# A change to a kernel

A Trainium2 kernel in raw Bass. Each change is traced through the code before it is run; then its result is given, and at the end why.

## The inputs

From the reference program:

~~~python
kernel_name = 'mk_recurrent_d4_jaxref_r8_e2b9bb'
~~~

The reference program's inputs, by name, type and shape:

~~~text
L0_attn_x: float32 [8, 256, 128]
L0_attn_qk_w: float32 [128, 256]
L0_attn_qk_b: float32 [256]
L0_attn_lepe_w: float32 [3, 128, 128]
L0_attn_lepe_b: float32 [128]
L0_ffn_in_proj_w: float32 [384, 128]
L0_ffn_in_proj_b: float32 [384]
L0_ffn_out_w: float32 [128, 128]
L0_ffn_out_b: float32 [128]
L0_ffn_ln1_g: float32 [128]
L0_ffn_ln1_b: float32 [128]
L0_ffn_router_w: float32 [8, 128]
L0_ffn_router_b: float32 [8]
L0_ffn_w1: float32 [8, 128, 128]
L0_ffn_b1: float32 [8, 128]
L0_ffn_w2: float32 [8, 128, 128]
L0_ffn_b2: float32 [8, 128]
L0_ffn_ln2_g: float32 [128]
L0_ffn_ln2_b: float32 [128]
L1_attn_ln_scale: float32 [128]
L1_attn_ln_bias: float32 [128]
L1_attn_W_hidden: float32 [128, 512]
L1_attn_b_hidden: float32 [512]
L1_attn_W_qk: float32 [128, 128]
L1_attn_b_qk: float32 [128]
L1_attn_os_weight: float32 [2, 128]
L1_attn_os_bias: float32 [2, 128]
L1_attn_W_out: float32 [256, 128]
L1_attn_b_out: float32 [128]
L1_ffn_Wr: float32 [128, 8]
L1_ffn_br: float32 [8]
L1_ffn_W1: float32 [8, 128, 512]
L1_ffn_b1: float32 [8, 512]
L1_ffn_W2: float32 [8, 512, 128]
L1_ffn_b2: float32 [8, 128]
L1_ffn_gamma: float32 [128]
L1_ffn_beta: float32 [128]
L1_ffn_token_mask: int32 [4, 256]
L2_attn_Wq: float32 [128, 128]
L2_attn_bq: float32 [128]
L2_attn_Wk: float32 [128, 128]
L2_attn_bk: float32 [128]
L2_attn_Wv: float32 [128, 128]
L2_attn_bv: float32 [128]
L2_ffn_wf: float32 [128, 128]
L2_ffn_uf: float32 [128, 128]
L2_ffn_bf: float32 [128]
L2_ffn_wi: float32 [128, 128]
L2_ffn_ui: float32 [128, 128]
L2_ffn_bi: float32 [128]
L2_ffn_wc: float32 [128, 128]
L2_ffn_uc: float32 [128, 128]
L2_ffn_bc: float32 [128]
L2_ffn_wo: float32 [128, 128]
L2_ffn_uo: float32 [128, 128]
L2_ffn_bo: float32 [128]
L2_ffn_in_c: float32 [128]
L3_attn_Wr: float32 [128, 2]
L3_attn_br: float32 [2]
L3_attn_step_bias: float32 [3]
L3_attn_ln1_g: float32 [128]
L3_attn_ln1_b: float32 [128]
L3_attn_ln2_g: float32 [128]
L3_attn_ln2_b: float32 [128]
L3_attn_ls1: float32 [128]
L3_attn_ls2: float32 [128]
L3_attn_Wqkv: float32 [128, 384]
L3_attn_Wout: float32 [128, 128]
L3_attn_Wgate: float32 [128, 128]
L3_attn_Win_ssm: float32 [128, 256]
L3_attn_conv_w: float32 [128, 1, 4]
L3_attn_conv_b: float32 [128]
L3_attn_Wout_ssm: float32 [128, 128]
L3_attn_Wg: float32 [128, 8]
L3_attn_W1: float32 [8, 128, 256]
L3_attn_W2: float32 [8, 256, 128]
L3_attn_W3: float32 [8, 128, 256]
L3_ffn_norm_scale: float32 [128]
L3_ffn_gate_w: float32 [128, 8]
L3_ffn_gate_b: float32 [8]
L3_ffn_mlp1_w: float32 [8, 128, 512]
L3_ffn_mlp1_b: float32 [8, 512]
L3_ffn_mlp2_w: float32 [8, 256, 128]
L3_ffn_mlp2_b: float32 [8, 128]
~~~

## The kernel

This version passes the check below. Parts that the changes do not touch are left out, as marked.

~~~python
import numpy as np
import concourse.bass as bass
from concourse import mybir
from concourse.alu_op_type import AluOpType as ALU
F32 = mybir.dt.float32
BF16 = mybir.dt.bfloat16
I32 = mybir.dt.int32
ACT = mybir.ActivationFunctionType
AX = mybir.AxisListType.X
P = 128
C = 128
NB, NS = 8, 256
NT = NB * NS // P
TOK = NB * NS
E = 8
# ... lines 16 to 18 left out
TILES = 40
# ... lines 20 to 24 left out
    def up(self):
        self.total[0] += 1
        return self.sem, self.step
    def at(self, k):
        return self.sem, (self.base + k + 1) * self.step
    def now(self):
        return self.sem, self.total[0] * self.step
# ... lines 32 to 40 left out
    for _ in range(idle):
        yield
    yield from lane
def take(lane, steps=1):
    for _ in range(steps):
        next(lane, None)
# ... lines 47 to 50 left out
def grow(ap, n):
    return ap.unsqueeze(1).broadcast_to((ap.shape[0], n, ap.shape[1]))
def grow_in(ap, n):
    return ap.unsqueeze(2).broadcast_to((ap.shape[0], ap.shape[1], n))
class Pack:
    def __init__(self, fields):
        self.at, n = {}, 0
# ... lines 58 to 63 left out
        return self
    def __getitem__(self, name):
        a, b = self.at[name]
# ... lines 67 to 73 stand in the diff
R0 = [("lepe_b", 128), ("out_b", 128), ("ln1_g", 128), ("ln1_b", 128),
      ("router_b", 8), ("b2", 1024)]
W1 = [("hidden", 512), ("qk", 128), ("out", 256), ("router", 8), ("ln_g", 1), ("ln_b", 1), ("qk_b", 1),
# ... lines 77 to 81 left out
W3 = [("q", 128), ("k", 128), ("v", 128), ("gate", 128), ("ssm", 256), ("ssm_out", 128), ("attn_out", 128),
# ... lines 83 to 117 left out
class Net:
    def __init__(self, nc, ins, out):
# ... lines 120 to 126 left out
        self.xn = sb("xn", [P, NT, C])
# ... lines 128 to 130 left out
        self.t1_ids = sb("t1", [P, NT, C + 2])
        self.t1 = self.t1_ids[:, :, 0:C]
# ... lines 133 to 135 left out
        w0, r0, w1, r1, w2, r2, w3, r3 = (Pack(f) for f in (W0, R0, W1, R1, W2, R2, W3, R3))
# ... lines 137 to 140 left out
        self.w3, self.r3 = w3.on(wts, 0), r3.on(wts, w3.width)
# ... lines 142 to 147 left out
        self.k8 = [sb(f"byexpert{i}", [P, NT, E]) for i in range(8)]
# ... lines 149 to 155 left out
        self.digits = sb("digits", [P, 8], I32)
# ... lines 157 to 171 left out
        self.rows = dt("rows", (TOK, C), F32, kind="Internal").ap()
        self.parts = [dt(f"{n}_parts", (3 * 8, NB, 16 * NS), BF16, kind="Internal").ap() for n in "qk"]
        self.D, self.A, self.G = self.sig("dve_step"), self.sig("act_step"), self.sig("pool_step")
    def sbuf(self, name, shape, dt=F32):
        return self.nc.alloc_sbuf_tensor(name, shape, dt)
    def sig(self, name, step=1):
        name = self.same.get(name, name)
        if name not in self.signals:
            self.signals[name] = ([0], self.nc.alloc_semaphore(f'{len(self.signals)}_{name}'))
        return Mark(*self.signals[name], step)
    def bank(self, i, n=512):
        return self.banks[:, i * 512:i * 512 + n]
# ... lines 184 to 195 left out
        self.D, self.A, self.G = n.D, n.A, n.G
# ... lines 197 to 222 left out
class Start(Stage):
# ... lines 224 to 229 left out
    def load(self, name, pack, rows=False):
        dst, src = pack.tensor[:, pack.start:pack.start + pack.width], self.n.ins[name]
        self.sync.dma_start(dst, src.broadcast_to((P, pack.width)) if rows else src).then_inc(*self.n.w_in[name].up())
    def sp(self):
# ... lines 234 to 241 left out
        clear = lambda i, tiles: sp.dma_start((n.ys if i == 1 else n.xs)[i].rearrange("(t p) c -> p t c", p=P),
                                              grow(n.zero[:, 0:C + (1, 0, 2, 1)[i]], tiles)).then_inc(*n.cleared[i].up())
# ... lines 244 to 287 left out
class Norm(Stage):
# ... lines 289 to 294 left out
        self.factors, self.rows_d, self.rows_a = n.sig("norm_factors"), n.sig("norm_rows_d"), n.sig("norm_rows_a")
# ... lines 296 to 301 left out
    def tile(self, t):
        for s in self.source(t):
            self.vector.wait_ge(*s)
    def dve(self):
        n, v, D, st = self.n, self.vector, self.D, self.n.stats
# ... lines 307 to 353 left out
    def pool(self):
        if self.gain is not None:
            g, G, d = self.gpsimd, self.G, self.dst[:, 11:NT, :]
# ... lines 357 to 362 left out
class Norms(Stage):
# ... lines 364 to 366 left out
    def setup(self):
        n = self.n
        self.factors, self.rows_d, self.rows_a = n.sig("norm_factors"), n.sig("norm_rows_d"), n.sig("norm_rows_a")
        self.variance, self.root = n.sig("norm_variance"), n.sig("norm_root")
        flat = [n.k8[i][:, 0:4, :].rearrange("p t e -> p (t e)") for i in (5, 6)]
# ... lines 372 to 392 left out
        n, v, D, st = self.n, self.vector, self.D, self.n.stats
# ... lines 394 to 432 left out
class Turn(Stage):
# ... lines 434 to 444 left out
        return self.out_a.at([p for p in range(4) if p not in self.by_dve].index(q))
    def pe(self):
# ... lines 447 to 449 left out
        for q in range(4):
            ps = n.bank(self.use_banks[q])
# ... lines 452 to 459 left out
    def shaped(self, q):
        d, ps = self.dst(q), self.n.bank(self.use_banks[q])
        return d, ps if len(d.shape) == 2 else ps.rearrange("p (b n) -> p b n", n=NS)
    def dve(self):
        v = self.vector
        for q in self.by_dve:
            d, ps = self.shaped(q)
# ... lines 467 to 471 left out
    def act(self):
        a = self.scalar
        for q in (p for p in range(4) if p not in self.by_dve):
            d, ps = self.shaped(q)
# ... lines 476 to 507 left out
class Router(Stage):
# ... lines 509 to 511 left out
        self.lg_mm, self.lg, self.top, self.asked, self.summed, self.placed, self.tiles, self.t_exp = (
            n.sig(f"route_{s}") for s in ("logits_mm", "logits", "top", "asked", "summed", "placed", "tiles", "exp"))
# ... lines 514 to 526 left out
        for _ in self.dve_top2_steps(lg):
            pass
    def dve_top2_steps(self, lg):
        n, v, D = self.n, self.vector, self.D
# ... lines 531 to 552 left out
        n, v, D, t = self.n, self.vector, self.D, self.n.v[9][:, :]
# ... lines 554 to 566 left out
    def pe_prefix(self, k, marks, bank):
        pe, ps = self.tensor, self.n.bank(bank)
        flat = marks[:, :, :].rearrange("p t e -> p (t e)")
# ... lines 570 to 572 left out
    def dve_prefix(self, k, out, bank):
        n, v, D, ps = self.n, self.vector, self.D, self.n.bank(bank)
        tot = n.k8[5][:, :, :].rearrange("p t e -> p (t e)")
        incl = n.k8[7][:, :, :].rearrange("p t e -> p (t e)")
# ... lines 577 to 580 left out
        v.tensor_tensor_scan(incl, self.c["scan_mask"], tot, 0.0, ALU.mult, ALU.add).then_inc(*D.up())
# ... lines 582 to 587 left out
        v, D, u = self.vector, self.D, self.n.k8[3][:, :, :]
# ... lines 589 to 592 left out
    def dve_slots(self, ohs, route, bank, pause=0):
        n, v, D = self.n, self.vector, self.D
# ... lines 595 to 598 left out
        for _ in range(pause):
            yield
        for _ in self.dve_place_steps(ohs, route, bank):
            pass
    def dve_place_steps(self, ohs, route, bank):
        n, v, D = self.n, self.vector, self.D
        idx, gates, expert_of = n.routes[route]
        at = n.k8[6][:, :, :]
# ... lines 607 to 615 left out
        v.tensor_tensor_scan(end, self.c["ones"][:, 0:E], rounded, 0.0, ALU.mult, ALU.add).then_inc(*D.up())
# ... lines 617 to 628 left out
                        self.c["tile_start"][0:1, :].unsqueeze(2).broadcast_to((1, TILES, E)), ALU.is_le).then_inc(*D.up())
# ... lines 630 to 636 left out
    def __init__(self, n, name, rows, table, route, fan, sources, limit=None, second=None, ids=None, pace=None, gates=None):
        self.ids, self.pace, self.gates = ids, pace, gates
        self.rows, self.table, self.route, self.fan, self.sources, self.limit = rows, table, route, fan, sources, limit
        self.second = second
        super().__init__(n)
        self.sent = n.sig(f"sent_{name}", 16)
# ... lines 643 to 654 left out
                g.tensor_copy(self.ids, self.c["row_id"]).then_inc(*self.G.up())
# ... lines 656 to 728 left out
        n, v, D = self.n, self.vector, self.D
# ... lines 730 to 739 left out
class GeluExperts(Stage):
    F, NF, TILES, RETURNS = 128, 1, 23, 16
    turn_banks, mid_bank, y_banks = (0, 1), 2, (6, 7)
    def __init__(self, n, xs, ys, sent, sources, weights1, weights2, b1, b2, gain, bias, route):
        self.xs, self.ys, self.sent, self.sources, self.w1, self.w2, self.route = xs, ys, sent, sources, weights1, weights2, route
# ... lines 745 to 753 left out
        cut = lambda first, k: [n.work[:, first + 128 * i:first + 128 * i + 128] for i in range(k)]
        self.rows = [n.work[:, (C + 1) * i:(C + 1) * (i + 1)] for i in range(4)]
        self.hT, self.wb, self.aT, self.yb = (cut(516 + 512 * i, k) for i, k in enumerate((4, 4, 4, self.RETURNS)))
    def returned(self, g):
        every = len(self.row_out)
        return self.row_out[g % every].at(4 * (g // every) + (3 if 4 * g + 4 <= self.TILES else 2))
# ... lines 760 to 778 left out
        pe, N, bank, tb, yb = self.tensor, self.TILES, self.n.bank, self.turn_banks, self.y_banks
# ... lines 780 to 864 left out
class FullExperts(Stage):
# ... lines 866 to 869 left out
    def setup(self):
# ... lines 871 to 875 left out
        w, flat = n.work, [a[:, :, :].rearrange("p t c -> p (t c)") for a in (n.g, n.t1_ids)]
        self.rows = [flat[k // NT][:, k % NT * 128:k % NT * 128 + 128] for k in range(20)]
# ... lines 878 to 887 left out
        at = 0
# ... lines 889 to 986 left out
class HeadsAttention(Stage):
    PROJ = (("k", 0), ("k", 1), ("q", 0), ("k", 2), ("k", 3), ("q", 1), ("q", 2), ("q", 3))
    def setup(self):
# ... lines 990 to 998 left out
        t1, g = (a[:, :, :].rearrange("p t c -> p (t c)") for a in (n.t1_ids, n.g))
# ... lines 1000 to 1006 left out
    def made(self, k):
        before = sum(self.pooled(i) for i in range(k))
# ... lines 1009 to 1020 left out
    def pe(self):
        n, pe, c, wq, bank = self.n, self.tensor, self.c, self.n.w0["qkv"], self.n.bank
# ... lines 1023 to 1035 left out
        for k in range(32):
            prod = self.prods[k % 6]
            pe.wait_ge(*self.made(k))
            if k < 16:
                t, sg = k // 2, k % 2
                for half in range(2):
                    ps = bank(2 + 2 * (t // 4) + half)[:, t % 4 * 128:t % 4 * 128 + 128]
# ... lines 1043 to 1067 left out
        n, v, D = self.n, self.vector, self.D
# ... lines 1069 to 1139 left out
        at = [3600]
# ... lines 1141 to 1154 left out
        n, pe, bank = self.n, self.tensor, self.n.bank
# ... lines 1156 to 1208 left out
        n, v, D, c = self.n, self.vector, self.D, self.c
# ... lines 1210 to 1307 left out
        n, v, D = self.n, self.vector, self.D
        heads = lambda a: a.rearrange("p (r h e) -> p r h e", r=4, e=16)
        rows = lambda a: a.rearrange("p (r c) -> p r c", c=C)
        for _ in range(4):
# ... lines 1312 to 1361 left out
        n, v, D = self.n, self.vector, self.D
# ... lines 1363 to 1377 left out
        self.sent = sent
        super().__init__(n)
    def dve(self):
        n, v, D = self.n, self.vector, self.D
# ... lines 1382 to 1391 left out
    def tile(self, t):
        n, v, D, four = self.n, self.vector, self.D, slice(t, t + 4)
        if t % 4 == 0:
            for s in self.source(t):
                v.wait_ge(*s)
            v.tensor_tensor(n.t1[:, four, :], n.t1[:, four, :], n.g[:, four, :], ALU.add).then_inc(*D.up())
            v.wait_ge(*D.now())
def layer0(n):
# ... lines 1400 to 1415 left out
    sent = Dispatch(n, "0", n.t1_ids[:, :, 0:C + 1], n.xs[0], 0, 1, [n.cleared[0].at(0), route.placed.at(0)], ids=n.t1_ids[:, :, C])
    features = LinearFeatures(n, route.asked.at(0))
    n.run(sent, features)
    experts = GeluExperts(n, n.xs[0], n.ys[0], sent.done(), [route.tiles.at(1), features.kv.at(3)], n.w0["w1"], n.w0["w2"], n.w0["b1"],
                          n.r0["b2"], n.w0["ln1_g"], n.w0["ln1_b"], 0)
    experts.turn_banks, experts.y_banks, experts.mid_bank = (2,), (6, 7), 3
    rows = LinearRows(n, features, conv)
# ... lines 1423 to 1429 left out
    gate = TurnedGate(n, norm.done, n.w0["ln2_g"], n.w0["ln2_b"])
# ... lines 1431 to 1542 left out
class RowMap(Stage):
    TILES = TOK * 5 // 4 // P
# ... lines 1545 to 1547 left out
    def setup(self):
        n, T = self.n, 2 * NT
        self.tiles, self.rows, self.slots, self.mm, self.made = (n.sig(f"map_{s}") for s in ("tiles", "rows", "slots", "mm", "made"))
        flat, t1 = n.work[:, 6656:8704], n.t1_ids[:, :, :].rearrange("p t c -> p (t c)")
# ... lines 1552 to 1554 left out
        self.both, self.flat = both, t1[:, 384:384 + T * self.TILES].bitcast(BF16)
# ... lines 1556 to 1576 left out
        n, v, D, T, N = self.n, self.vector, self.D, 2 * NT, self.TILES
# ... lines 1578 to 1605 left out
class Route1(Router):
# ... lines 1607 to 1666 left out
    def dve(self):
        n, v, D, c, CAP = self.n, self.vector, self.D, self.c, self.CAP
        idx, gates, _ = n.routes[0]
# ... lines 1670 to 1684 left out
        v.tensor_copy(n.digits[:, :], c["digits"]).then_inc(*D.up())
# ... lines 1686 to 1773 left out
class WeightedNorm(Norm):
# ... lines 1775 to 1777 left out
    def gate(self, i, t):
        return self.n.routes[0][1][:, i, t:t + 1]
    def tile(self, t):
        n, v, D, q = self.n, self.vector, self.D, slice(t, t + 4)
        if t % 4:
            return
        for s in self.source(t):
            v.wait_ge(*s)
        if t < 12:
            for k in range(t, t + 4):
                v.scalar_tensor_tensor(out=n.t1[:, k, :], in0=n.t1[:, k, :], scalar=self.gate(0, k), in1=n.xn[:, k, :], op0=ALU.mult,
                                       op1=ALU.add).then_inc(*D.up())
        else:
            v.wait_ge(*self.first.at(3))
            v.tensor_tensor(n.t1[:, q, :], n.t1[:, q, :], n.xn[:, q, :], ALU.add).then_inc(*D.up())
        v.wait_ge(*self.second.at(t + 3))
        v.wait_ge(*D.now())
        v.tensor_tensor(n.t1[:, q, :], n.t1[:, q, :], n.g[:, q, :], ALU.add).then_inc(*D.up())
        v.wait_ge(*D.now())
# ... lines 1797 to 1811 left out
def layer1(n, before):
# ... lines 1813 to 1823 left out
    experts = FullExperts(n, n.ys[1], [lane.done() for lane in lanes], [n.cleared[1].at(0), kept.kept.at(0), route.map.made.at(0)], route.map)
# ... lines 1825 to 1830 left out
    gate = TurnedGate(n, norm.done, n.w1["gamma"], n.w1["beta"])
# ... lines 1832 to 1885 left out
        n, v, D, st = self.n, self.vector, self.D, self.st
# ... lines 1887 to 1929 left out
class RotaryWeights(Stage):
    def setup(self):
        self.mm, self.n.rotated = self.n.sig("rotary_weights_mm"), self.n.sig("rotary_weights")
    def pe(self):
        n, pe, w2, ps = self.n, self.tensor, self.n.w2, self.n.bank(7)
# ... lines 1935 to 2022 left out
        n, v, D = self.n, self.vector, self.D
# ... lines 2024 to 2066 left out
    recurrence.after = [before.done(0), before.done(NT - 1)]
# ... lines 2068 to 2073 left out
    fill.after = [recurrence.done(NT - 1)]
    n.run(fill)
    return recurrence
class HeadSpace(Stage):
    ROWS, FILLED = 96, 48
# ... lines 2079 to 2121 left out
    def pe_pass1(self, s, bank):
        n, pe, b, h = self.n, self.tensor, s // 16, s % 16
        q, k, ps = self.qs[b % 2], self.ks[b % 2], n.bank(bank)
# ... lines 2125 to 2139 left out
    def pe_maxima(self, b, half, bank=5):
# ... lines 2141 to 2147 left out
    def dve_maxima(self, b, half, bank=5):
        v, D, mp, m = self.vector, self.D, self.mparts[half], self.n.bank(bank)[0:16, 0:128]
# ... lines 2150 to 2249 left out
class HeadFill(Stage):
# ... lines 2251 to 2255 left out
        first, rows = heads.FILLED, P - heads.FILLED
# ... lines 2257 to 2264 left out
    def pool(self):
        g, heads, G = self.gpsimd, self.n.heads, self.G
# ... lines 2267 to 2290 left out
        for _ in range(2):
# ... lines 2292 to 2295 left out
class ConvWeights(Stage):
# ... lines 2297 to 2301 left out
    def pool(self):
# ... lines 2303 to 2310 left out
        for w in ("ssm_out", "attn_out"):
            g.tensor_tensor(n.w3[w], n.w3[w], n.r3["ls1"], ALU.mult).then_inc(*self.made.up())
        yield
class Gates3(Stage):
    def setup(self):
# ... lines 2316 to 2321 left out
        n.alpha, n.wsum = n.v[11][:, :], n.v[12][:, :]
        flat = n.xn[:, :, :].rearrange("p t c -> p (t c)")
        self.sgb, self.zb, self.xcb = (flat[:, 512 * i:512 * i + 512] for i in (1, 2, 3))
    def pe(self):
        n, pe, w3, bank = self.n, self.tensor, self.n.w3, self.n.bank
# ... lines 2327 to 2356 left out
                ins = pe.matmul(bank(2)[:, q * 128:(q + 1) * 128], tile(4 * j + q), w3["gate"], start=True, stop=True)
            ins.then_inc(*self.g_mm.up())
            yield
    def act(self):
        n, a, r3 = self.n, self.scalar, self.n.r3
        h = n.v[14][:, :]
        rows = lambda x: x.rearrange("p (r c) -> p r c", c=C)
# ... lines 2364 to 2367 left out
        a.activation(h, self.hl[:, :, 1], ACT.Sigmoid, bias=r3["step_b"][:, 0:1]).then_inc(*self.h.up())
        for j in range(4):
            if j == 1:
                a.wait_ge(*self.told.at(0))
                a.activation(h, self.hl[:, :, 1], ACT.Sigmoid, bias=r3["step_b"][:, 1:2]).then_inc(*self.h.up())
# ... lines 2373 to 2390 left out
    def dve(self):
        n, v, D, w3, r3 = self.n, self.vector, self.D, self.n.w3, self.n.r3
        rem, wsum, h = n.v[13][:, :], n.wsum, n.v[14][:, :]
        v.wait_ge(*n.w_in["r3"].at(0))
        v.wait_ge(*self.lg_mm.at(0))
        v.tensor_tensor(self.hl, n.bank(3, NT * 2).rearrange("p (t n) -> p t n", n=2), grow(r3["halt_b"], NT), ALU.add).then_inc(*self.lg.up())
        yield
        yield
        for j in range(4):
# ... lines 2400 to 2406 left out
            if j == 2:
# ... lines 2408 to 2412 left out
                v.tensor_tensor(rem, rem, h, ALU.subtract).then_inc(*D.up())
# ... lines 2414 to 2420 left out
            v.scalar_tensor_tensor(out=self.xcb, in0=n.bank(1), scalar=w3["conv_b"], in1=self.sgb, op0=ALU.add,
                                   op1=ALU.mult).then_inc(*self.gated.up())
            v.wait_ge(*self.gated.at(j))
# ... lines 2424 to 2428 left out
class RouteFfn(Router):
# ... lines 2430 to 2444 left out
    def act(self):
# ... lines 2446 to 2450 left out
        a.wait_ge(*self.top.at(0))
# ... lines 2452 to 2454 left out
    def dve(self):
        n, v, D, r3 = self.n, self.vector, self.D, self.n.r3
# ... lines 2457 to 2462 left out
        v.tensor_tensor(n.v[8][:, :], n.v[7][:, :], n.v[6][:, :], ALU.subtract).then_inc(*self.top.up())
        yield from self.dve_slots([n.k8[1], n.k8[2]], 1, 0, 2)
class HeadsSoftmax(Stage):
# ... lines 2466 to 2469 left out
    def pe(self):
        n, pe, h, bank, w3 = self.n, self.tensor, self.h, self.n.bank, self.n.w3
        for s in self.free:
            pe.wait_ge(*s)
        for s in range(128 + 9):
# ... lines 2475 to 2477 left out
            if s < 128:
                q, k, ps = h.qs[b % 2], h.ks[b % 2], bank(2 + s % 3)
# ... lines 2480 to 2523 left out
            if m >= 0 and m % 16 == 15:
                pe.wait_ge(*h.otT.at(m // 16))
# ... lines 2526 to 2534 stand in the diff
            if s == 124:
                self.mix.pe_prefix(0)
            self.experts.beside_pe(s)
            yield
    def dve(self):
# ... lines 2540 to 2543 left out
        mix = self.mix
        factors, choose, gates, place = mix.dve_factors(0), mix.dve_choose(0), mix.dve_gates(0), mix.dve_place_group(0)
        for s in range(128 + 9):
# ... lines 2547 to 2566 left out
            if m >= 0 and m % 16 == 15:
                mb = m // 16
                v.wait_ge(*h.vals.at(mb))
                v.wait_ge(*h.out_mm.at(mb))
# ... lines 2571 to 2587 stand in the diff
    def act(self):
        n, a, h, bank = self.n, self.scalar, self.h, self.n.bank
        for s in self.free:
# ... lines 2591 to 2593 left out
        for s in range(128 + 9):
            if s < 128:
# ... lines 2596 to 2598 left out
                a.activation(h.PT[s % 8], bank(2 + s % 3), ACT.Exp, scale=float(np.float32(8.0) ** np.float32(-0.5))).then_inc(*h.exp.up())
# ... lines 2600 to 2607 left out
            if m >= 0 and m % 16 == 15:
                if m // 16:
                    a.wait_ge(*h.out_mm.at(m // 16 - 1))
                a.wait_ge(*h.ot_t.at(m // 16))
# ... lines 2612 to 2621 stand in the diff
    def pool(self):
        n, g, G, h = self.n, self.gpsimd, self.G, self.h
        for s in self.free:
            g.wait_ge(*s)
        g.wait_ge(*G.now())
        send, blend = self.sent.pool(), self.blend
        def some(k):
            for _ in range(k):
                next(send, None)
        def values(b):
            if b >= 2:
                g.wait_ge(*h.pv.at(4 * (b - 2) + 3))
            g.tensor_copy(h.Vs[b % 2][:, :, :, 0:8], n.t1[:, 2 * b:2 * b + 2, :].rearrange("p r (h x) -> p r h x", h=16)).then_inc(*h.vals.up())
# ... lines 2635 to 2648 stand in the diff
        for s in self.free:
            sp.wait_ge(*s)
        for s in range(128):
# ... lines 2652 to 2661 left out
class Blend(Stage):
# ... lines 2663 to 2670 left out
    def base(self, b):
        n, g, two = self.n, self.gpsimd, slice(2 * b, 2 * b + 2)
        g.wait_ge(*self.norms.late_done(2 * b + 1))
        g.tensor_tensor(n.s[:, two, :], n.s[:, two, :], n.xn[:, two, :], ALU.add).then_inc(*self.based.up())
    def rows(self, b):
        n, g, two, steps = self.n, self.gpsimd, slice(2 * b, 2 * b + 2), self.gated
        t_, s_ = n.t1[:, two, :], n.s[:, two, :]
        g.wait_ge(*n.heads.out.at(b))
        g.tensor_tensor(t_, t_, n.g[:, two, :], ALU.mult).then_inc(*steps.up())
        g.wait_ge(*steps.now())
        g.tensor_tensor(t_, t_, grow_in(n.alpha[:, two], C), ALU.mult).then_inc(*steps.up())
        g.wait_ge(*steps.now())
        g.wait_ge(*self.based.at(b))
        g.tensor_tensor(s_, s_, t_, ALU.add).then_inc(*self.made.up())
    def early(self, t):
        n, v = self.n, self.vector
        v.wait_ge(*self.done(t))
        v.bn_stats(n.stats[:, t, :], n.s[:, t, :]).then_inc(*self.D.up())
    def dve(self):
        n, v, two = self.n, self.vector, slice(14, 16)
        v.wait_ge(*n.heads.out.at(7))
        v.tensor_tensor(n.t1[:, two, :], n.t1[:, two, :], n.g[:, two, :], ALU.mult).then_inc(*self.D.up())
        v.wait_ge(*self.D.now())
        v.wait_ge(*self.based.at(7))
        for t in (14, 15):
            v.scalar_tensor_tensor(out=n.s[:, t, :], in0=n.t1[:, t, :], scalar=n.alpha[:, t:t + 1], in1=n.s[:, t, :], op0=ALU.mult,
                                   op1=ALU.add).then_inc(*self.made_d.up())
        yield
class MixRoute(Router):
    GROUPS, ROOM, PACE = ((0, 8), (8, 16)), 2048, 4
    def __init__(self, n, blend):
        self.blend = blend
        super().__init__(n)
    def setup(self):
        super().setup()
        n = self.n
# ... lines 2707 to 2719 stand in the diff
        n, pe, bank = self.n, self.tensor, (1, r)[g]
        for s in free:
            pe.wait_ge(*s)
        for k in range(4):
            t = 8 * g + 4 * r + k
            pe.wait_ge(*self.row(t))
            ins = pe.transpose(n.bank(bank)[:, k * 128:(k + 1) * 128], n.t1[:, t, :], self.c["ident"])
        ins.then_inc(*self.turned.up())
    def act_rows(self, g):
        n, a = self.n, self.scalar
        a.wait_ge(*self.factors.at(g))
        for t in range(*self.GROUPS[g]):
            if t % 3 == 2:
                a.activation(n.t1[:, t, :], n.s[:, t, :], ACT.Identity, bias=n.v[5][:, t:t + 1],
                             scale=n.v[4][:, t:t + 1]).then_inc(*self.rows_a.up())
    def act_turned(self, g, r):
        n, a, first = self.n, self.scalar, 8 * g + 4 * r
        a.wait_ge(*self.turned.at(2 * g + r))
        a.activation(n.g[:, first:first + 4, :], n.bank((1, r)[g]).rearrange("p (t c) -> p t c", c=C), ACT.Identity,
                     bias=n.w3["ln2_b"], scale=n.w3["ln2_g"]).then_inc(*self.copied.up())
# ... lines 2740 to 2743 left out
            for k in range(4 * r, 4 * r + 4):
                ins = pe.matmul(n.bank(1 - g)[:, k * E:(k + 1) * E], n.g[:, 8 * g + k, :], w, start=True, stop=True)
        ins.then_inc(*self.lg_mm.up())
# ... lines 2747 to 2752 stand in the diff
        ins.then_inc(*self.summed.up())
    def act_exps(self, g):
        n, a, T = self.n, self.scalar, self.group(g)
        lg, p2 = n.k8[0][:, T, :], n.v[1][:, T]
# ... lines 2757 to 2760 left out
    def dve_factors(self, g):
# ... lines 2762 to 2765 left out
        v.tensor_tensor(diff, st[:, :, 1], st[:, :, 4], ALU.subtract).then_inc(*D.up())
# ... lines 2767 to 2793 left out
            v.scalar_tensor_tensor(out=y, in0=t, scalar=1.5, in1=y, op0=ALU.add, op1=ALU.mult).then_inc(*D.up())
            yield
# ... lines 2796 to 2801 stand in the diff
                v.tensor_scalar(n.t1[:, t, :], n.s[:, t, :], n.v[4][:, t:t + 1], n.v[5][:, t:t + 1], ALU.mult,
                                ALU.add).then_inc(*self.rows_d.up())
                yield
    def dve_first(self):
        v, D = self.vector, self.D
        v.tensor_scalar(self.bases[0], self.c["iota8"], float(self.ROOM), None, ALU.mult).then_inc(*D.up())
        for m in self.marks:
            v.tensor_scalar(m[:, 8, :], self.c["iota8"], 0.0, None, ALU.mult).then_inc(*D.up())
    def dve_choose(self, g):
        n, v, D, T = self.n, self.vector, self.D, self.group(g)
        lg, first, second, u, l2 = (n.k8[i][:, T, :] for i in (0, 1, 2, 3, 4))
        top, next_, low, p2 = (n.v[i][:, T] for i in (6, 7, 8, 1))
# ... lines 2814 to 2837 left out
        v.tensor_tensor(self.marks[g][:, 0:8, :], first, second, ALU.add).then_inc(*self.asked.up())
        yield
        v.tensor_tensor(lg, lg, grow_in(top, E), ALU.subtract).then_inc(*self.less.up())
        yield
        v.tensor_tensor(p2, next_, top, ALU.subtract).then_inc(*self.p2.up())
        yield
    def dve_gates(self, g):
# ... lines 2845 to 2863 left out
        v.tensor_tensor(gates[:, 0, T], Z, sm, ALU.mult).then_inc(*self.gated.up())
        v.tensor_tensor(gates[:, 1, T], p2, sm, ALU.mult).then_inc(*self.gated.up())
        yield
    def dve_place_group(self, g):
        n, v, D, T = self.n, self.vector, self.D, self.group(g)
# ... lines 2869 to 2876 stand in the diff
            v.tensor_tensor(u, n.k8[1 + i][:, T, :], at, ALU.mult).then_inc(*D.up())
            v.wait_ge(*D.now())
# ... lines 2879 to 2882 left out
    def dve_tiles(self):
# ... lines 2884 to 2886 left out
        v.tensor_tensor(end, end, first, ALU.subtract).then_inc(*D.up())
# ... lines 2888 to 2895 left out
        v.tensor_tensor_scan(end, self.c["ones"][:, 0:E], rounded, 0.0, ALU.mult, ALU.add).then_inc(*D.up())
        v.tensor_scalar(past, rounded, -1.0, float(self.ROOM), ALU.mult, ALU.add).then_inc(*D.up())
        v.wait_ge(*D.now())
        v.tensor_tensor(tf, end[0:1, :].unsqueeze(1).broadcast_to((1, TILES, E)),
                        self.c["tile_start"][0:1, :].unsqueeze(2).broadcast_to((1, TILES, E)), ALU.is_le).then_inc(*D.up())
# ... lines 2901 to 2911 left out
        v.tensor_tensor(n.row_of[:, :], n.tile_n[:, :], self.c["tile_start"][0:1, :], ALU.add).then_inc(*self.tiles.up())
        yield
    def pool_group(self, g):
# ... lines 2915 to 2918 left out
        p.wait_ge(*self.gated.at(2 * g + 1))
        p.wait_ge(*self.placed.at(2 * g + 1))
        for j in range(2):
            if j:
                p.wait_ge(*self.sent.at(16 * g + 7))
            p.tensor_copy(n.t1_ids[:, T, C + 1], gates[:, j, T])
            if j:
                p.tensor_scalar(ids, ids, float(TOK), None, ALU.add).then_inc(*self.G.up())
            else:
                p.tensor_copy(ids, self.c["row_id"][:, T]).then_inc(*self.G.up())
            p.wait_ge(*self.G.now())
            for k, t in enumerate(range(*self.GROUPS[g])):
                if k % self.PACE == 0 and k:
                    p.wait_ge(*self.sent.at(16 * g + 8 * j + k - 1))
                p.indirect_dma_start(n.xs[2][:, :], bass.IndirectOffsetOnAxis(ap=idx[:, j, t:t + 1], axis=0),
# ... lines 2934 to 2940 stand in the diff
        self.begin, self.route, self.mix, self.after = begin, route, mix, after
        super().__init__(n)
    def setup(self):
        n, wk = self.n, self.n.work
        self.row_in = [n.sig(f"expert_in{u}", 16) for u in range(8)]
        self.row_out = [n.sig(f"expert_back{u}", 16) for u in range(self.RETURNS // 4)]
# ... lines 2947 to 2969 left out
    def returned(self, g):
        every = len(self.row_out)
        return self.row_out[g % every].at(2 * (g // every) + 1)
# ... lines 2973 to 2978 left out
    def sp(self):
# ... lines 2980 to 2982 left out
        def rows(t):
            if t < self.TILES:
                if t == self.FFN:
                    sp.wait_ge(*self.mix.sent_done())
                    sp.wait_ge(*self.mix.tiles.at(1))
                if t >= 8:
                    sp.wait_ge(*self.turned.at(t - 8))
                    sp.wait_ge(*self.told(t - 8))
                if self.ffn(t):
                    src = n.xs[3][t * P:(t + 1) * P, :]
                else:
                    k = t - self.FFN
                    src = n.xs[2][bass.ds(sp.value_load(n.row_of[0:1, k:k + 1], min_val=0, max_val=134 * P), P), :]
                sp.dma_start(self.rows[t % 8][:, 0:src.shape[1]], src).then_inc(*self.row_in[t % 8].up())
# ... lines 2997 to 3002 left out
    def pe_turn(self, t):
# ... lines 3004 to 3011 left out
        if t == self.ALONE:
            pe.wait_ge(*self.mix.placed.at(3))
        pe.wait_ge(*self.row_in[t % 8].at(t // 8))
        pe.transpose(self.turn_bank(t), self.rows[t % 8][:, 0:C], self.c["ident"]).then_inc(*self.turned.up())
    def pe_load(self, t):
# ... lines 3017 to 3021 left out
        if t == self.FFN:
            pe.wait_ge(*self.mix.tiles.at(0))
# ... lines 3024 to 3068 left out
    def act_turned(self, t):
        n, a, w3 = self.n, self.scalar, self.n.w3
        if t < self.TILES:
            gain, bias = (w3["norm"], 0.0) if self.ffn(t) else (w3["ln2_g"], w3["ln2_b"])
            a.wait_ge(*self.prod1.at(t - 4))
            a.wait_ge(*self.turned.at(t))
            a.activation(self.hT[t % 4], self.turn_bank(t), ACT.Identity, scale=gain, bias=bias).then_inc(*self.xT.up())
# ... lines 3076 to 3114 left out
    def dve_sum(self, t):
# ... lines 3116 to 3123 left out
        v.tensor_tensor(hm, self.mid(t), n.r3["mlp1_b"][:, bass.ds(off * 4, 512)], ALU.add).then_inc(*self.sum.up())
# ... lines 3125 to 3140 left out
    def dve_y(self, m):
        n, v = self.n, self.vector
        if m % 2 == 0 and m >= self.RETURNS:
            v.wait_ge(*self.returned((m - self.RETURNS) // 2))
        v.wait_ge(*self.prod2.at(m))
        if self.ffn(m):
            v.scalar_tensor_tensor(out=self.yb[m % self.RETURNS], in0=self.y_bank(m), scalar=1.0 / self.ALPHA,
                                   in1=n.r3["mlp2_b"][:, bass.ds(self.dve_off[m], 128)], op0=ALU.mult, op1=ALU.add).then_inc(*self.y.up())
        else:
            k = m - self.FFN
            v.wait_ge(*self.told(m))
            v.tensor_scalar(self.yb[m % self.RETURNS], self.y_bank(m), n.gate_of[:, k:k + 1], None, ALU.mult).then_inc(*self.y.up())
# ... lines 3153 to 3168 left out
        if s in (130, 133):
            self.dve_sum((130, 133).index(s))
    def pool(self):
# ... lines 3172 to 3177 stand in the diff
            ys = n.ys[3] if self.ffn(t) else n.ys[2]
            g.wait_ge(*self.told(t))
# ... lines 3180 to 3185 stand in the diff
        self.blend, self.mix, self.experts = blend, mix, experts
        super().__init__(n)
    def begin(self, eng):
        for s in self.experts.after:
            eng.wait_ge(*s)
    def pe(self):
        e, m = self.experts, self.mix
# ... lines 3193 to 3277 left out
    def pool(self):
        return self.experts.pool()
    def sp(self):
        return self.experts.sp()
class FfnGate(Stage):
    def __init__(self, n, rows, got, sent, idle, pause):
        self.rows, self.got, self.sent, self.idle, self.pause = rows, got, sent, idle, pause
        super().__init__(n)
    def setup(self):
        n = self.n
        self.ffn, self.silu, self.early_made, self.parts = (n.sig(f"end_{s}") for s in ("ffn", "silu", "early", "parts"))
# ... lines 3289 to 3301 stand in the diff
        v.scalar_tensor_tensor(out=n.g[:, t, :], in0=self.rows[0][:, t, :], scalar=gates[:, 0, t:t + 1], in1=n.xn[:, t, :],
                               op0=ALU.mult, op1=ALU.add).then_inc(*self.D.up())
# ... lines 3304 to 3306 left out
    def quarter(self, q, k):
        n, v = self.n, self.vector
        a = lambda x: x[:, 4 * q:4 * q + 4, :]
        if k == 0:
            v.wait_ge(*self.silu.at(q))
            v.wait_ge(*self.early_made.at(2 * (4 * q + 3)))
# ... lines 3313 to 3316 left out
        else:
            v.wait_ge(*self.early_made.at(2 * (4 * q + 3) + 1))
            v.tensor_tensor(a(n.g), a(n.g), a(n.t1), ALU.mult).then_inc(*self.D.up())
# ... lines 3320 to 3329 stand in the diff
                self.gate_rows(piece)
            elif piece:
# ... lines 3332 to 3334 left out
    def act(self):
        n, a = self.n, self.scalar
        for _ in range(self.idle + NT + self.pause):
# ... lines 3338 to 3373 left out
def layer3(n, before):
# ... lines 3375 to 3384 left out
    softmax.sent, softmax.norms = sent3, norms
    softmax.free = [gates.rows.at(3), gates.g.at(3), parts.values.at(3), parts.low.at(7), n.heads.mp.at(1)] + [n.heads.put_done(u) for u in (5, 6, 7)]
    blend = Blend(n, norms)
    mix = MixRoute(n, blend)
    softmax.blend, softmax.mix = blend, mix
    experts = LastExperts(n, [n.heads.pass2.at(111), sent3.done()], route, mix, [n.heads.out.at(7)])
    softmax.experts = experts
    n.run(softmax)
    n.run(blend)
# ... lines 3394 to 3400 stand in the diff
    n.run(got)
    n.run(Ending(n, rows, got))
def build(nc, ins, out):
    n = Net(nc, ins, out.rearrange("(t p) c -> p t c", p=P))
    before = layer0(n)
    before = layer1(n, before)
    n.run(Load3(n))
    before = layer2(n, before)
    layer3(n, before)
def constants():
# ... lines 3411 to 3420 left out
    t["rope_cos"] = np.concatenate([np.cos(ang)] * 2)
    t["rope_sin"] = np.concatenate([-np.sin(ang), np.sin(ang)])
    rot = np.eye(P)
    rot[2 * np.arange(64) + 1, 2 * np.arange(64)] = -1
    rot[2 * np.arange(64), 2 * np.arange(64) + 1] = 1
    t["rot2"] = rot
    inv = f(10000.0) ** (np.arange(0, 64, 2, dtype=f) / f(64))
    rad = n[:, None] / inv
    t["rope2"] = np.repeat(np.stack((np.sin(rad), np.cos(rad)), axis=-1).reshape(NS, -1), 2, axis=-1).T
    t["iota8"] = np.tile(np.arange(8), (P, 1))
# ... lines 3431 to 3436 stand in the diff
    t["digit_sum"] = (i[:, None] // 16 == i[None, :] // 16) & (i[:, None] % 16 > 0)
    t["digit_first"] = i[:, None] == 16 * np.arange(8)[None, :]
    t["iota128"] = np.tile(i, (P, 1))
    t["row_id"] = i[:, None] + P * np.arange(NT)[None, :]
    return t
def packed(fields, values):
    return np.ascontiguousarray(np.concatenate([np.asarray(values[n], np.float32).reshape(-1, w) for n, w in fields], axis=1))
def lay_out(a):
    T = np.transpose
    even_first = np.r_[0:C:2, 1:C:2]
# ... lines 3447 to 3500 left out
~~~

## The check

Each version is built for the chip and then run in the instruction-level simulator with its race detector on. The run must end, and the outputs must be finite and agree with the reference within bounds. A version can fail by a data race, a semaphore race, a deadlock, NaN or inf, wrong values, a read of memory that it has not written, or a refusal by the build. The simulator fills memory that was never written with NaN and refuses most reads of bytes that still belong to an earlier tile.

## Change 1, to the kernel above

~~~diff
--- before.py
+++ after.py
@@ -67,7 +67,7 @@
         return self.tensor[:, self.start + a:self.start + b]
 CONSTS = [("ident", 128), ("ones", 128), ("before", 128), ("swap", 128), ("heads", 8), ("kv_mask", 128),
           ("rope_cos", 256), ("rope_sin", 256), ("rot2", 128), ("rope2", 256), ("iota8", 8), ("iota320", 8),
-          ("tile_start", 40), ("scan_mask", 128), ("digits", 8), ("digit_sum", 128), ("digit_first", 8), ("row_id", 16), ("iota128", 128)]
+          ("tile_start", 40), ("scan_mask", 128), ("scan_mask8", 64), ("digits", 8), ("digit_sum", 128), ("digit_first", 8), ("row_id", 16), ("iota128", 128)]
 W0 = [("q", 128), ("k", 128), ("lepe", 384), ("qkv", 384), ("out", 128), ("router", 8), ("q_b", 1), ("k_b", 1),
       ("mq_b", 1), ("mk_b", 1), ("mv_b", 1), ("ln1_g", 1), ("ln1_b", 1), ("ln2_g", 1), ("ln2_b", 1), ("b1", 8), ("head_at", 1024),
       ("w1", 1024), ("w2", 1024)]
@@ -2526,9 +2526,9 @@
                 for r in range(2):
                     ins = pe.matmul(bank(5)[:, r * 128:(r + 1) * 128], h.otTb[:, r * 128:(r + 1) * 128], w3["attn_out"], start=True, stop=True)
                 ins.then_inc(*h.out_mm.up())
-            if s == 114:
+            if s == 113:
                 self.mix.pe_turn(0, 0, [h.mx.at(127)])
-            if s == 117:
+            if s == 116:
                 self.mix.pe_turn(0, 1, [self.mix.copied.at(0)])
             if s == 119:
                 self.mix.pe_logits(0)
@@ -2571,17 +2571,15 @@
                 v.tensor_copy(n.t1[:, 2 * mb:2 * mb + 2, :], bank(5, 256).rearrange("p (r c) -> p r c", r=2)).then_inc(*h.out.up())
             if s == 16:
                 self.mix.dve_first()
-            if s >= 41 and (s - 41) % 16 in (0, 2) and s < 128:
-                self.blend.early((s - 41) // 16 * 2 + (s - 41) % 16 // 2)
-            if s in (132, 134):
-                self.blend.early((s - 108) // 2)
-            if s >= 92:
-                take(factors, 1 if s < 108 else 2)
+            if s >= 30 and (s - 30) % 16 in (0, 2):
+                self.blend.early((s - 30) // 16 * 2 + (s - 30) % 16 // 2)
+            if s >= 82:
+                take(factors)
             if s >= 120:
                 take(choose, 5)
-            if s >= 124:
+            if s >= 125:
                 take(gates, 2)
-            if s >= 126:
+            if s >= 127:
                 take(place, 3)
             self.experts.beside_dve(s)
             yield
@@ -2612,10 +2610,8 @@
                 a.activation(h.otTb, bank(5, 256), ACT.Copy).then_inc(*h.otT.up())
             if s % 8 == 4 and s < 128:
                 self.norms.late(s // 8)
-            if s == 112:
-                self.mix.act_rows(0)
-            if s in (115, 118):
-                self.mix.act_turned(0, (s - 115) // 3)
+            if s in (114, 117):
+                self.mix.act_turned(0, (s - 114) // 3)
             if s == 123:
                 self.mix.act_exps(0)
             yield
@@ -2635,14 +2631,15 @@
         values(0)
         values(1)
         for w in range(8):
-            some(1)
-            if w >= 2:
-                blend.rows(w - 2)
-            some(4)
+            some(3)
+            if w >= 1:
+                blend.rows(w - 1)
+            some(2)
             blend.base(w)
             if w < 6:
                 values(w + 2)
-        blend.rows(6)
+            if w == 6:
+                self.mix.pool_rows(0)
         yield from self.mix.pool_group(0)
     def sp(self):
         h, sp = self.h, self.sync
@@ -2707,13 +2704,20 @@
         self.less, self.p2, self.exps = (n.sig(f"route3_{s}") for s in ("less", "p2", "exps"))
         self.factors, self.rows_d, self.rows_a = n.sig("norm_factors"), n.sig("norm_gained_d"), self.t_exp
         self.turned, self.copied, self.sent = n.sig("turned"), n.sig("turned_out_a"), n.sig("sent_2", 16)
-        self.gated = self.top
+        self.gated, self.rows_p = self.top, n.sig("norm_gained_p")
         self.marks = [a[:, 0:9, :] for a in (n.chosen, n.tie)]
         self.bases = [n.e8[i][:, :] for i in range(3)]
     def group(self, g):
         return slice(*self.GROUPS[g])
     def row(self, t):
-        return self.rows_a.at(t // 3) if t % 3 == 2 else self.rows_d.at(t - t // 3)
+        if t < 8:
+            return self.rows_p.at(t)
+        return self.rows_a.at((t - 8) // 3) if t % 3 == 2 else self.rows_d.at(t - 8 - (t - 7) // 3)
+    def pool_rows(self, g):
+        n, p = self.n, self.gpsimd
+        p.wait_ge(*self.factors.at(g))
+        for t in range(*self.GROUPS[g]):
+            p.tensor_scalar(n.t1[:, t, :], n.s[:, t, :], n.v[4][:, t:t + 1], n.v[5][:, t:t + 1], ALU.mult, ALU.add).then_inc(*self.rows_p.up())
     def sent_done(self):
         return self.sent.at(2 * NT - 1)
     def pe_turn(self, g, r, free):
@@ -2747,6 +2751,11 @@
     def pe_prefix(self, g):
         pe, ps, marks = self.tensor, self.n.bank(1, 9 * E).rearrange("p (t e) -> p t e", e=E), self.marks[g]
         pe.wait_ge(*self.asked.at(g))
+        if g == 0:
+            flat = marks[:, 0:8, :].rearrange("p t e -> p (t e)")
+            pe.matmul(self.n.bank(1)[:, 0:64], self.c["before"], flat, start=True, stop=True)
+            pe.matmul(self.n.bank(1)[:, 64:128], self.c["ones"], flat, start=True, stop=True).then_inc(*self.summed.up())
+            return
         pe.matmul(ps, self.c["before"], marks, start=True, stop=False)
         for k in range(8):
             ins = pe.matmul(ps[:, k + 1:9, :], self.c["ones"], grow(marks[:, k, :], 8 - k), start=False, stop=(k == 7))
@@ -2796,6 +2805,8 @@
         v.wait_ge(*D.now())
         v.scalar_tensor_tensor(out=nmr, in0=both, scalar=-0.5, in1=y, op0=ALU.mult, op1=ALU.mult).then_inc(*self.factors.up())
         yield
+        if g == 0:
+            return
         v.wait_ge(*self.factors.at(g))
         for t in range(*self.GROUPS[g]):
             if t % 3 != 2:
@@ -2869,8 +2880,21 @@
         at, u, out, idx = n.k8[6][:, T, :], n.k8[3][:, T, :], n.v[9][:, T], n.routes[0][0]
         ps = n.bank(1, 9 * E).rearrange("p (t e) -> p t e", e=E)
         v.wait_ge(*self.summed.at(g))
-        v.tensor_tensor(at, ps[:, 0:8, :], grow(self.bases[g], 8), ALU.add).then_inc(*D.up())
-        v.tensor_tensor(self.bases[g + 1], ps[:, 8, :], self.bases[g], ALU.add).then_inc(*D.up())
+        if g == 0:
+            tot, incl = (n.k8[i][:, T, :].rearrange("p t e -> p (t e)") for i in (5, 7))
+            v.tensor_copy(tot.rearrange("p (e t) -> p e t", t=8),
+                          n.bank(1)[:, 64:128].rearrange("p (t e) -> p e t", e=E)).then_inc(*D.up())
+            v.tensor_tensor(at, n.bank(1)[:, 0:64].rearrange("p (t e) -> p t e", e=E), grow(self.bases[0], 8), ALU.add).then_inc(*D.up())
+            v.wait_ge(*D.now())
+            v.tensor_tensor_scan(incl, self.c["scan_mask8"], tot, 0.0, ALU.mult, ALU.add).then_inc(*D.up())
+            v.wait_ge(*D.now())
+            v.tensor_tensor(tot, incl, tot, ALU.subtract).then_inc(*D.up())
+            v.tensor_tensor(self.bases[1], incl.rearrange("p (e t) -> p e t", t=8)[:, :, 7], self.bases[0], ALU.add).then_inc(*D.up())
+            v.wait_ge(*D.now())
+            v.tensor_tensor(at, at, tot.rearrange("p (e t) -> p t e", t=8), ALU.add).then_inc(*D.up())
+        else:
+            v.tensor_tensor(at, ps[:, 0:8, :], grow(self.bases[g], 8), ALU.add).then_inc(*D.up())
+            v.tensor_tensor(self.bases[g + 1], ps[:, 8, :], self.bases[g], ALU.add).then_inc(*D.up())
         yield
         for i in range(2):
             v.wait_ge(*D.now())
@@ -2934,7 +2958,8 @@
                                      n.t1_ids[:, t, :], None).then_inc(*self.sent.up())
                 yield
 class LastExperts(Stage):
-    FFN, TILES, RETURNS, AHEAD = 39, 78, 28, 3
+    FILLED = 16
+    FFN, TILES, RETURNS, AHEAD, SPACED = 39, 78, 28, 3, 16
     EARLY, LOOP, ALONE = 4, 8, 11
     ALPHA = 1.702
     def __init__(self, n, begin, route, mix, after):
@@ -3172,6 +3197,7 @@
         g, n = self.gpsimd, self.n
         for _ in self.mix.pool_group(1):
             pass
+        early = self.gate.early()
         for t in range(self.TILES):
             if t % 2 == 0 and t >= 2 * len(self.row_out):
                 g.wait_ge(*self.returned(t // 2 - len(self.row_out)))
@@ -3180,6 +3206,11 @@
             g.wait_ge(*self.y.at(t))
             g.indirect_dma_start(ys[:, :], bass.IndirectOffsetOnAxis(ap=n.back_to[:, t:t + 1], axis=0), self.yb[t % self.RETURNS], None,
                                  bounds_check=ys.shape[0] - 1, oob_is_err=False).then_inc(*self.row_out[t // 2 % len(self.row_out)].up())
+            if t < self.SPACED and t % 4 == 3:
+                g.wait_ge(*self.returned(t // 2 - 1))
+                g.wait_ge(*self.returned(t // 2))
+            if t >= self.FILLED:
+                take(early)
             yield
 class Opening(Stage):
     def __init__(self, n, blend, mix, experts):
@@ -3289,13 +3320,18 @@
     def pieces(self):
         return [0, 1, 2, 3, 4, 5, (0, 0), 6, (0, 1), 7, (0, 2), 8, 9, (1, 0), 10, (1, 1), 11, (1, 2), 12, 13, (2, 0), 14, (2, 1), 15, (2, 2),
                 None, (3, 0), (3, 1), (3, 2)]
-    def early(self, t):
-        n, v = self.n, self.vector
-        v.scalar_tensor_tensor(out=n.s[:, t, :], in0=n.s[:, t, :], scalar=n.wsum[:, t:t + 1], in1=n.xn[:, t, :], op0=ALU.mult,
-                               op1=ALU.add).then_inc(*self.early_made.up())
-        if t == 0:
-            v.wait_ge(*self.sent)
-        v.tensor_scalar(n.t1[:, t, :], n.r3["ls2"], n.wsum[:, t:t + 1], None, ALU.mult).then_inc(*self.early_made.up())
+    def early(self):
+        n, p, G = self.n, self.gpsimd, self.G
+        p.wait_ge(*self.sent)
+        for t in range(NT):
+            s, t1, w = n.s[:, t, :], n.t1[:, t, :], n.wsum[:, t:t + 1]
+            p.tensor_scalar(s, s, w, None, ALU.mult).then_inc(*G.up())
+            yield
+            p.wait_ge(*G.now())
+            p.tensor_tensor(s, s, n.xn[:, t, :], ALU.add).then_inc(*self.early_made.up())
+            yield
+            p.tensor_scalar(t1, n.r3["ls2"], w, None, ALU.mult).then_inc(*self.early_made.up())
+            yield
     def gate_rows(self, t):
         n, v, gates = self.n, self.vector, self.n.routes[1][1]
         v.wait_ge(*self.got.done(t))
@@ -3320,10 +3356,7 @@
     def dve(self):
         for _ in range(self.idle):
             yield
-        for t in range(NT):
-            self.early(t)
-            yield
-        for _ in range(self.pause):
+        for _ in range(NT + self.pause):
             yield
         for k, piece in enumerate(self.pieces()):
             if isinstance(piece, int):
@@ -3394,7 +3427,7 @@
     xt = n.xT[:, :, :].rearrange("p b n -> p (b n)")[:, 0:NT * C]
     ffn_rows = [a.rearrange("p (t c) -> p t c", c=C) for a in (xt, n.tT[:, :])]
     ffn_got = Back(n, ffn_rows, n.ys[3], experts.done(experts.FFN), "ffn")
-    gate = FfnGate(n, ffn_rows, ffn_got, mix.sent_done(), 32, 2)
+    experts.gate = gate = FfnGate(n, ffn_rows, ffn_got, mix.sent_done(), 32, 2)
     n.run(Opening(n, blend, mix, experts), gate, Later(ffn_got, experts.FFN + 6))
     rows = [n.work[:, i * 2048:(i + 1) * 2048].rearrange("p (t c) -> p t c", c=C) for i in range(2)]
     got = Back(n, rows, n.ys[2], experts.done(experts.TILES) + [gate.ffn.at(NT - 1)], "mix", both=True)
@@ -3431,6 +3464,7 @@
     t["iota320"] = np.tile(np.arange(8) * 320, (P, 1))
     t["tile_start"] = np.tile(np.arange(TILES) * P, (P, 1))
     t["scan_mask"] = np.tile(i % NT != 0, (P, 1))
+    t["scan_mask8"] = np.tile(i[0:64] % 8 != 0, (P, 1))
     digit = i[:, None] % 16 * 16.0 ** np.arange(7, -1, -1)[None, :]
     digit[i % 16 >= 4, 0] = 0x7F000000
     t["digits"] = digit
~~~

### Trace

1. Hunks in order.
 - CONSTS gains `scan_mask8` (64 columns). It is defined at the end as `i[0:64] % 8 != 0`.
 - HeadsSoftmax.pe: `pe_turn(0, r)` moves from s=114/117 to 113/116 (bank 1, `turned`).
 - HeadsSoftmax.dve: `blend.early` now runs at s=30+16k and 32+16k, `factors` from 82, `gates` from 125, `place` from 127.
 - HeadsSoftmax.act: `act_rows(0)` goes and `act_turned` moves to 114/117.
 - HeadsSoftmax.pool: `blend.rows(w-1)` replaces `w-2`, and `mix.pool_rows(0)` runs at w=6.
 - MixRoute: new signal `rows_p`, rewritten `row(t)`, new `pool_rows`. `dve_factors(0)` returns before its row loop.
 - MixRoute prefix: group 0 uses two matmuls in bank 1 and a scan through `k8[5]`, `k8[7]`.
 - LastExperts.pool: extra `returned` waits for t<16, and `take(early)` from t=16.
 - FfnGate: `early` becomes a Pool generator over `n.s` and `n.t1`. The gate is stored on `experts`.

2. Constants. `scan_mask8` is 64 columns under the same name in both places, 256 B per partition. The total cannot be formed from the printed lines. The scan runs over 64 elements laid out `(e t)` with t=8, so the zeros at columns 0, 8, 16, ... reset it at each expert. The mask fits.

3. `blend.early`. First trips: s=30 gives tile 0, s=32 gives tile 1. Middle: s=78 gives (48//16)*2 = 6, s=80 gives 7. Last: s=126 gives 12, s=128 gives 12+1=13. The next would be s=142, beyond 136. Tiles 0..13 are each covered once, and tiles 6 and 7 precede s=82, where `factors` begins.

4. Pool order: does `rows(w-1)` lock against the values it needs? `rows(k)` runs at w=k+1 and waits `heads.out.at(k)`. By then `values(k+2)` has been issued at w=k (for k<6), and `out(k)` needs values only up to batch k+1. `rows(k)` also waits `based.at(k)`, from `base(k)` at w=k. Last trip: w=7 does `rows(6)`, the one formerly after the loop. All of 0..6 are covered, with batch 7 left to `Blend.dve`. No cycle appears.

5. `pool_rows(0)` at w=6 waits `factors.at(0)`. DVE makes that from tiles 0..7, whose `blend.rows(0..3)` were issued at w≤4. DVE's `early(12)` at s=126 needs `rows(6)`, behind `pool_rows(0)`, but the factors steps were begun at s=82. Operands of the Pool instruction are `n.s`, `n.t1`, `n.v`, all used as SBUF buffers by Pool or by `tensor_scalar` elsewhere. Between s=82 and 112 there are 31 steps. The old schedule had 16 from 92 to 107 plus 2 for each of 108..113, or 28, including rows. The new one has no less room.

6. `row(t)` for t<8 gives `rows_p.at(t)`. `pool_rows` increments once for each of 0..7, so `at(7)` needs 8 increments and gets 8.

7. `row(t)` for t≥8, ACT part: `rows_a.at((t - 8) // 3)`. `act_rows(1)` increments at t=8, 11, 14, with indices 0, 1, 2. With `act_rows(0)` gone these are the 1st to 3rd increments. Consistent.

8. `row(t)` for t≥8, DVE part: `self.rows_d.at(t - 8 - (t - 7) // 3)`. The increments come from `for t in range(*self.GROUPS[g])` with `if t % 3 != 2`. Group 0 now returns first through `if g == 0: return`. Group 1 is 8..15, giving 9, 10, 12, 13, 15: five increments, true indices 0, 1, 2, 3, 4.
 - t=9: 1 - 2//3 = 1 (true 0). One increment late.
 - t=10: 2 - 3//3 = 1 (true 1).
 - t=12: 4 - 5//3 = 3 (true 2). One late.
 - t=13: 5 - 6//3 = 3 (true 3).
 - t=15: 7 - 8//3 = 7 - 2 = 5 (true 4).

9. Is the old formula a fair cross-check? `t - t // 3` gives 0, 1, 2, 3, 4, 5 for t=0, 1, 3, 4, 6, 7 and 6, 7, 8, 9, 10 for 9, 10, 12, 13, 15. That is exact for eleven increments. Subtracting the six that group 0 no longer makes gives 0..4, not 1, 1, 3, 3, 5. The new expression is wrong, not the count.

10. Does `at(5)` ask for a sixth increment? `at` returns `(self.base + k + 1) * self.step`, with step 1, so base+6. DVE supplies base+5 from this loop. The waits for 9 and 12 are merely late, since the loop has no PE dependence between rows. The wait for 15 is not.

11. Is t=15 waited on? `pe_turn` does `t = 8 * g + 4 * r + k` and `pe.wait_ge(*self.row(t))`. With g=1, r=1, k=3, t=15. The `turned` increment hangs on the transpose after that wait, so `turned.at(3)` never comes. ACT's `act_turned(1, 1)` waits on it, then `copied`, the group 1 logits, `asked`, `placed`, and Pool's `pool_group(1)`, which waits `gated.at(3)` and `placed.at(3)`. All later work of the layer depends on these.

12. Could another stage raise `norm_gained_d`? `sig` shares a semaphore by name, and the alias map is left out. In the passing version the exact indices 0..10 left no stray increment between the mark's creation and these rows. Any later user of the name would sit behind the halted group 1 routing. No printed line supplies a sixth increment.

13. Group 0 prefix: the two matmuls write bank 1 columns 0:64 and 64:128, each `start=True, stop=True`. By the Trainium skill's PSUM page a `first_mm` clears only bits, not data, and nothing accumulates here, so the first result stays. DVE copies totals to `tot`, waits, scans, waits, subtracts, forms `bases[1]` from element t=7, waits, and adds. The arithmetic equals the old cross-tile prefix.

14. LastExperts.pool: at t=3 the waits are `returned(0)` and `returned(1)`. Scatters 0..3 are already issued, giving two increments on each of `row_out[0]` and `row_out[1]`, which matches `2 * (g // every) + 1` = 1. At t=15: `returned(6)` (t=12, 13) and `returned(7)` (t=14, 15), both issued. No self-lock. `take(early)` makes 62 calls from t=16 to 77, against 48 yields. `early` first waits `self.sent`, which needs group 1 dispatched.

15. Weighing. The first fault is certain on every schedule: PE's wait for row 15 asks for six increments of `rows_d` where group 1 makes five. The late waits for 9 and 12 do no damage. No earlier race or wrong value was found in the group 0 path. The forecast is that the kernel stops, with PE waiting in `pe_turn(1, 1)` and the other engines behind it.

Verdict before the run: it deadlocks (chance of passing: 4 in 100).

### Result

The version deadlocked.

~~~text
DeadlockException: Deadlock detected!
simulate(): machine quiescent with 63 timeline(s) still parked — deadlock:
  core 0 I-13116: parked on SemWait { wait: SyncWait { sync_type: semaphore, id: 150, ant_name: Some("50_route_logits_mm"), wait_mode: sem_ge_imm, wait_value: Some(5), wait_reg: None }, receive_overhead_ns: 7 }
  core 0 I-14835: parked on SemWait { wait: SyncWait { sync_type: semaphore, id: 129, ant_name: Some("29_turned"), wait_mode: sem_ge_imm, wait_value: Some(28), wait_reg: None }, receive_overhead_ns: 8 }
[cut]
~~~

## Trying a fix

Steps 8 to 11 found it: PE's `row(15)` wait lacks a sixth increment. The message, cut before any PE entry, shows `29_turned` awaited at 28 and `50_route_logits_mm` at 5, likely `turned.at(3)` and group 1's `lg_mm`. Step 9's corrected index is needed; `rows_a` and `rows_p` count correctly.

~~~diff
--- before.py
+++ after.py
@@ -2713,5 +2713,5 @@
         if t < 8:
             return self.rows_p.at(t)
-        return self.rows_a.at((t - 8) // 3) if t % 3 == 2 else self.rows_d.at(t - 8 - (t - 7) // 3)
+        return self.rows_a.at((t - 8) // 3) if t % 3 == 2 else self.rows_d.at(t - t // 3 - 6)
     def pool_rows(self, g):
         n, p = self.n, self.gpsimd
~~~

The index becomes 0, 1, 2, 3, 4 for rows 9, 10, 12, 13, 15, so each wait asks for exactly its own row's increment and the last for five. No memory or instruction is added. What remains is what the stop hid: the Pool `early` generator's operands, the spaced `returned` waits, and left-out lines that may use `norm_gained_p`, `k8[5]` or `k8[7]`. Their printed order looks sound, so a pass is likelier than not. Chance of passing: 80 in 100.

The patched version passed the check.

The run confirms that the corrected index ends the stop and that the rest of the change passes with it; the patched version was not run on a chip. The patch cures the fault, adds no order and gives up nothing of the change. "cut before any PE entry" says too much: the printed entries name no engine. The two readings marked likely rest on left-out lines. No hunk was tested alone.

## Why change 1 failed

The deciding rule comes from the code: `at(k)` asks for `base + k + 1` increments, so a wait must not ask for more than are issued. Before the change, `t - t // 3` matched the eleven increments of both groups exactly. A chip would be harmed too: the Trainium skill's page on debugging hangs lists unsatisfiable semaphore waits as a cause of hangs.

The trace in hindsight. The forecast was right. Steps 8 to 11 decided it.

Step 11 overstates: "All later work of the layer depends on these". The SP loads of expert tiles 0 to 7 read `n.xs[3]` and, in `rows(t)`, wait on the mix only at `t == self.FFN`.

Step 12 rested on the left-out alias map, and steps 11 and 15 on the left-out place of the group 1 turn. The deadlock, and its end once only the index was corrected, settle the doubt that some stray increment might serve row 15. The pass of the patched version supports steps 3 to 7, 13 and 14 under this check.

To carry over. When a change removes some of a signal's increments and rewrites its index formula, tabulate the formula for every remaining producer, and check that each wait covers its producer's own increment and that none asks for more increments than are still issued.
